# A change to a kernel

A Trainium2 kernel in raw Bass. Each change is traced through the code before it is run; then its result is given, and at the end why.

## The inputs

From the reference program:

~~~python
kernel_name = 'mk_conv_preact_d2_conv_nchw512_r2_d25f9b'
_drawn_inputs = setup_inputs
def setup_inputs(seed: int=0):
    np.random.seed(seed)
    _w = jnp.asarray
    def _rec_inputs():
        import jax
        import jax.numpy as jnp
        _gk = jax.random.key(seed)
        x = -0.0001546 + 1 * jax.random.normal(jax.random.fold_in(_gk, 1), (8, 256, 64, 64), jnp.float32)
        return x
    x = _rec_inputs()
    def _L0_conv_setup():
        import jax, jax.numpy as jnp
        import numpy as np
        WS = 8
        SHIFT = 4
        HEADS = 16
        key = jax.random.key(seed)
        k1, k2, k3 = jax.random.split(key, 3)
        x = jax.random.normal(k1, (16, 256, 64, 64), dtype=jnp.float32)
        w = jax.random.normal(k2, (HEADS, WS * WS, WS * WS), dtype=jnp.float32) * 0.02
        b = jax.random.normal(k3, (HEADS, WS * WS), dtype=jnp.float32) * 0.02
        return {'x': x, 'w': w, 'b': b}
    _L0_conv_all = _L0_conv_setup()
    _L0_conv_in = {k: v for k, v in _L0_conv_all.items() if k in ('w', 'b')}
    del _L0_conv_all
    def _L1_conv_setup():
        import jax, jax.numpy as jnp
        from jax import lax
        import numpy as np
        DIM = 8
        BN_EPS = 1e-05
        ATT_EPS = 1e-15
        key = jax.random.key(seed)
        ks = jax.random.split(key, 6)
        B, C, H, W = (2, 256, 64, 64)
        total_dim = 256
        c3 = 3 * total_dim
        x = jax.random.normal(ks[0], (B, C, H, W), dtype=jnp.float32)
        w_qkv = jax.random.normal(ks[1], (c3, C), dtype=jnp.float32) * 0.02
        w_dw = jax.random.normal(ks[2], (c3, 1, 5, 5), dtype=jnp.float32) * 0.05
        w_pw = jax.random.normal(ks[3], (c3, 8, 1, 1), dtype=jnp.float32) * 0.1
        w_proj = jax.random.normal(ks[4], (256, 2 * total_dim), dtype=jnp.float32) * 0.02
        bn_gamma = jnp.ones((256,), jnp.float32)
        bn_beta = jnp.zeros((256,), jnp.float32)
        bn_mean = jnp.zeros((256,), jnp.float32)
        bn_var = jnp.ones((256,), jnp.float32)
        return {'x': x, 'w_qkv': w_qkv, 'w_dw': w_dw, 'w_pw': w_pw, 'w_proj': w_proj, 'bn_gamma': bn_gamma, 'bn_beta': bn_beta, 'bn_mean': bn_mean, 'bn_var': bn_var}
    _L1_conv_all = _L1_conv_setup()
    _L1_conv_in = {k: v for k, v in _L1_conv_all.items() if k in ('w_qkv', 'w_dw', 'w_pw', 'w_proj', 'bn_gamma', 'bn_beta', 'bn_mean', 'bn_var')}
    del _L1_conv_all
    return {'x': x, 'L0_conv_w': _L0_conv_in['w'], 'L0_conv_b': _L0_conv_in['b'], 'L1_conv_w_qkv': _L1_conv_in['w_qkv'], 'L1_conv_w_dw': _L1_conv_in['w_dw'], 'L1_conv_w_pw': _L1_conv_in['w_pw'], 'L1_conv_w_proj': _L1_conv_in['w_proj'], 'L1_conv_bn_gamma': _L1_conv_in['bn_gamma'], 'L1_conv_bn_beta': _L1_conv_in['bn_beta'], 'L1_conv_bn_mean': _L1_conv_in['bn_mean'], 'L1_conv_bn_var': _L1_conv_in['bn_var']}
def setup_inputs(seed=0):
    import zlib
    import numpy as np
    out = dict(_drawn_inputs(seed))
    spreads = {'L1_conv_bn_gamma': (1.0, 0.6),
     'L1_conv_bn_beta': (0.0, 0.1),
     'L1_conv_bn_mean': (0.0, 0.1),
     'L1_conv_bn_var': (1.0, 0.6)}
    factors = {'L0_conv_b': 2.844,
     'L1_conv_w_qkv': 8.0,
     'L1_conv_w_dw': 8.0,
     'L1_conv_w_pw': 8.0,
     'L1_conv_w_proj': 8.0}
    for name, (base, spread) in spreads.items():
        noise = np.random.default_rng([zlib.crc32(name.encode()), seed]).standard_normal(out[name].shape)
        drawn = base * np.exp(spread * noise) if base else spread * noise
        out[name] = jnp.asarray(drawn.astype(out[name].dtype))
    for name, factor in factors.items():
        out[name] = (out[name] * factor).astype(out[name].dtype)
    return out
~~~

## The kernel

This version passes the check below. Parts that the changes do not touch are left out, as marked.

~~~python
from contextlib import ExitStack
import concourse.bass as bass
from concourse import mybir
F32 = mybir.dt.float32
F32R = mybir.dt.float32r
ALU = mybir.AluOpType
ACT = mybir.ActivationFunctionType
AX = mybir.AxisListType
P = 128
B, C, H, W = 8, 256, 64, 64
CT = C // P
GN_CH = 8
GN_EPS = 1e-5
WS, SHIFT, MIX_HEADS = 8, 4, 16
MIX_CH = C // MIX_HEADS
WIN_ROWS = (H + WS) // WS
# ... lines 17 to 19 left out
GROUPS = WIN_ROWS // WR
GP = WR * PAIRS
FILLS = (GP + 1) // 2
D = 8
AH = 32
HT = P // D
QT = 6
NB = 16
PBK = NB + 1
PN = PBK * PBK
NPH = 16
POS = NB * NB
TAP = 8
# ... lines 33 to 36 left out
def at_least(eng, sem, value):
    if isinstance(value, int) and value <= 0:
        return
    eng.wait_ge(sem, value)
class Own:
    def __init__(self, eng, start):
        self.eng, self.start = eng, start
    def wait_ge(self, sem, value):
        if not isinstance(value, int):
            self.eng.wait_ge(self.start, 1)
        self.eng.wait_ge(sem, value)
def over_image_pairs(eng, body):
    body(0, False)
    with eng.Fori(1, B // 2 - 1) as i:
        body(i, False)
    body(B // 2 - 1, True)
class Chain:
    def __init__(self, eng, sem):
        self.eng, self.sem, self.base, self.n = eng, sem, 0, 0
    def __call__(self, ins):
        self.n += 1
        ins.then_inc(self.sem, 1)
        self.eng.wait_ge(self.sem, self.base + self.n)
def norm_moments(dve, bst, x, pieces):
    for ct, k in pieces:
        last = dve.bn_stats(bst[:, ct, k, :], x[:, ct, 512 * k:512 * k + 512])
    return last
def norm_scale(dve, chain, b, T, mv, bst, stat_ps, sem):
# ... lines 65 to 68 left out
    def centre():
        chain.base, chain.n = NORM_CHAIN * b, 0
        dve.wait_ge(sem["group_sum"], 2 * b + 1)
        chain(dve.tensor_tensor(T["dm"][:, :], mv[:, :, 0], stat_ps[:, 0:2], ALU.subtract))
        chain(dve.tensor_tensor(T["sq"][:, :], T["dm"][:, :], T["dm"][:, :], ALU.mult))
        dve.tensor_tensor(T["vc"][:, :], T["sq"][:, :], mv[:, :, 1], ALU.add).then_inc(sem["moments"], 1)
    def variance():
        dve.wait_ge(sem["group_sum"], 2 * b + 2)
        dve.tensor_scalar(T["ve"][:, :], stat_ps[:, 2:4], GN_EPS, None, ALU.add).then_inc(sem["var"], 1)
    def scale():
# ... lines 79 to 85 left out
        dve.scalar_tensor_tensor(T["nb"][:, :], stat_ps[:, 0:2], -1.0, T["sc"][:, :], ALU.mult,
# ... lines 87 to 90 left out
def norm_group_sums(pe, b, T, mv, stat_ps, gavg, sem):
    def means():
        pe.wait_ge(sem["moments"], 2 * b + 1)
        pe.matmul(stat_ps[:, 0:2], gavg[:, :], mv[:, :, 0], start=True, stop=True).then_inc(sem["group_sum"], 1)
    def variances():
        pe.wait_ge(sem["moments"], 2 * b + 2)
        pe.matmul(stat_ps[:, 2:4], gavg[:, :], T["vc"][:, :], start=True, stop=True).then_inc(sem["group_sum"], 1)
    return means, variances
# ... lines 99 to 106 left out
def make_constants(nc, ctx, two_phases, K):
# ... lines 108 to 120 left out
    K["pw_loaded"], K["bn_loaded"] = (ctx.enter_context(nc.semaphore(n)) for n in ("pw_loaded", "bn_loaded"))
# ... lines 122 to 126 left out
    K["w_qkv"] = two_phases.enter_context(nc.sbuf_tensor("wq_raw", [P, QT, C], F32))
# ... lines 128 to 151 left out
def window_mixing(nc, K, x_in, w_mix, b_mix, w_qkv, w_dw, x1_dram, taps_dram):
    with ExitStack() as ctx:
        def sb(name, shape, dt=F32):
            return ctx.enter_context(nc.sbuf_tensor(name, shape, dt))
        def psum(name, shape):
            return ctx.enter_context(nc.psum_tensor(name, shape, F32))
        def sem(name):
            return ctx.enter_context(nc.semaphore(name))
        x = K["images"]
        xpad = sb("xpad", [P, CT, PAIRS, H + WS, 16])
        xT = sb("xT", [P, 2, GP, C])
        yT = sb("yT", [P, 2, GP, C])
        w_raw = sb("w_raw", [P, MIX_HEADS, P])
        wT = sb("wT", [P, MIX_HEADS, P])
        b_raw = sb("b_raw", [MIX_HEADS, WS * WS])
        b_wide = sb("b_wide", [MIX_HEADS, P])
        w_in = sb("w_in", [P, MIX_HEADS, WS * WS])
        dw = sb("dw", [P, QT, 25])
        flip = sb("flip", [P, 25])
        shifted = sb("shifted", [P, NPH, TAP * TAP])
        side = sb("side", [P, 2])
        bias = sb("mix_bias", [P, MIX_HEADS])
        bst = sb("mbst", [P, CT, 8, 6])
        mv = sb("mmv", [P, CT, 2])
        T, ns = norm_tiles(sb, sem, "m")
        def norm_of(b):
# ... lines 178 to 187 stand in the diff
        pad_zero = sem("pad_zero")
        dw_loaded, dw_laid, taps_out = sem("dw_loaded"), sem("dw_laid"), K["taps_out"]
        LOAD_ROWS = ((0, 16), (16, 40), (40, 64))
        STORE_ROWS = ((0, 20), (20, 44), (44, 64))
        x_loaded = [[sem(f"x_loaded{i}_{g}") for g in range(GROUPS)] for i in range(2)]
        x_stored = K["x_stored"]
        t_full, t_taken = sem("t_full"), sem("t_taken")
        m_full, m_taken = sem("m_full"), sem("m_taken")
        k_full, k_taken = sem("k_full"), sem("k_taken")
        xn_ready = sem("xn_ready")
        counted = sem("m_counted")
        N_T, N_M, N_K = GROUPS * FILLS, GROUPS * MIX_HEADS // 2, 3 * WIN_ROWS
        def load_matrices(eng, w):
            for r in range(WS):
                p0 = 16 * r + 8 * w
                eng.dma_start(w_in[p0:p0 + 8, :, :], w_mix[:, 8 * r:8 * r + 8, :].rearrange("h i j -> i h j"))\
                    .then_inc(w_loaded, 16)
        block = ctx.enter_context(nc.Block())
        @block.sync
        def _(sp):
            load_matrices(sp, 0)
            sp.dma_start(b_raw[:, :], b_mix[:, :]).then_inc(b_loaded, 16)
            for t in range(QT):
                src = w_qkv.rearrange("(h k c) i -> k h c i", k=3, c=D)[t // 2, HT * (t % 2):HT * (t % 2) + HT, :, :]
                sp.dma_start(K["w_qkv"][:, t, :], src).then_inc(K["wq_loaded"], 16)
                rows = w_dw.rearrange("(h k c) i y x -> k h c (i y x)", k=3, c=D)[t // 2, HT * (t % 2):HT * (t % 2) + HT, :, :]
                sp.dma_start(dw[:, t, :], rows).then_inc(dw_loaded, 16)
            def body(i, last):
                for par in range(2):
                    b = 2 * i + par
                    for g in range(GROUPS):
                        y0, y1 = STORE_ROWS[g]
                        sp.wait_ge(k_taken, N_K * b + 3 * WR * (g + 1))
                        sp.dma_start(x1_dram[b, :, W * y0:W * y1].rearrange("(t p) n -> p t n", p=P),
                                     x[par][:, :, W * y0:W * y1]).then_inc(x_stored[par][g], 16)
            over_image_pairs(sp, body)
# ... lines 224 to 261 left out
        def _(act):
            load_matrices(act, 1)
            act.wait_ge(b_loaded, 16)
            act.activation(b_wide[:, :].rearrange("h (r w c) -> h r w c", w=2, c=8),
                           b_raw[:, :].rearrange("h (r c) -> h r c", c=8).unsqueeze(2).broadcast_to([MIX_HEADS, WS, 2, WS]),
                           ACT.Copy).then_inc(b_ready, 1)
            act.wait_ge(b_turned, 1)
            act.activation(bias[:, :], k_ps[:, 0, 0:MIX_HEADS], ACT.Copy).then_inc(b_ready, 1)
            for f in range(MIX_HEADS // 4):
                act.wait_ge(w_turned, f + 1)
                act.activation(wT[:, 4 * f:4 * f + 4, :].rearrange("p h m -> p (h m)"), (t_ps, m_ps)[f // 2][:, f % 2, :],
                               ACT.Copy).then_inc(w_ready, 1)
            def normalise(b, par):
                act.wait_ge(ns["scale"], b + 1)
                at_least(act, t_full, N_T * b)
                for ct in range(CT):
                    for q0, q1, c0, c1 in ((0, 1, SHIFT, 16), (1, PAIRS - 1, 0, 16), (PAIRS - 1, PAIRS, 0, SHIFT)):
                        x0 = 16 * q0 + c0 - SHIFT
                        cols = (q1 - q0) * (c1 - c0)
                        src = x[par][:, ct, :].rearrange("p (h w) -> p h w", w=W)[:, :, x0:x0 + cols]\
                            .rearrange("p h (q c) -> p h q c", q=q1 - q0)
                        dst = xpad[:, ct, q0:q1, SHIFT:SHIFT + H, c0:c1].rearrange("p q h c -> p h q c")
                        last = act.activation(dst, src, ACT.Identity, bias=T["nb"][:, ct:ct + 1],
                                              scale=T["sc"][:, ct:ct + 1])
                last.then_inc(xn_ready, 1)
                act.wait_ge(xn_ready, b + 1)
                act.activation(T["used"][:, 0:1], T["sc"][:, 0:1], ACT.Copy).then_inc(ns["scaled"], 1)
            norm_std(act, 0, T, ns)
            act.wait_ge(pad_zero, 1)
            normalise(0, 0)
            def body(i, last_body):
                for par in range(2):
                    b = 2 * i + par
                    for g in range(GROUPS):
                        at_least(act, m_full, N_M * b + (MIX_HEADS // 2) * (g - 1))
                        for f in range(FILLS):
                            n = FILLS * g + f
# ... lines 299 to 305 stand in the diff
                        normalise(b + 1, 1 - par)
            over_image_pairs(act, body)
        @block.tensor
        def _(pe):
            pe.wait_ge(b_ready, 1)
            pe.wait_ge(K["const_done"], CONST_STEPS)
            pe.transpose(k_ps[:, 0, 0:MIX_HEADS], b_wide[:, :], K["ident"][0:MIX_HEADS, 0:MIX_HEADS]).then_inc(b_turned, 1)
            pe.wait_ge(w_zero, 3)
            for f in range(MIX_HEADS // 4):
                for j in range(4):
                    last = pe.transpose((t_ps, m_ps)[f // 2][:, f % 2, P * j:P * j + P], w_raw[:, 4 * f + j, :],
                                        K["ident"][:, :])
                last.then_inc(w_turned, 1)
            for link in norm_group_sums(pe, 0, T, mv, stat_ps, K["gavg"], ns):
                link()
            pe.wait_ge(w_ready, MIX_HEADS // 4)
# ... lines 322 to 333 stand in the diff
                for hp in range(MIX_HEADS // 2):
                    if hp in between:
                        between[hp]()
                    n = (MIX_HEADS // 2) * g + hp
                    if hp == 0:
                        pe.wait_ge(t_taken, N_T * b + FILLS * (g + 1))
                    at_least(pe, m_taken, N_M * b + n - 1)
                    for j in range(2):
                        h = 2 * hp + j
                        last = pe.matmul(m_ps[:, n % 2, j * GP * MIX_CH:(j + 1) * GP * MIX_CH], wT[:, h, :],
                                         xT[:, (g + par) % 2, :, MIX_CH * h:MIX_CH * h + MIX_CH],
                                         start=True, stop=True)
                    last.then_inc(m_full, 1)
            def turn_back(b, g, par, r):
                wy = WR * g + r
                pe.wait_ge(m_taken, N_M * b + (MIX_HEADS // 2) * (g + 1))
                for u in range(3):
                    at_least(pe, k_taken, N_K * b + 3 * wy + u - 2)
                    for q, ct in ([(q, u) for q in range(4)] if u < CT else [(4, 0), (4, 1)]):
                        o = P * q if u < CT else P * ct
                        last = pe.transpose(k_ps[:, u, o:o + P], yT[:, (g + par) % 2, PAIRS * r + q, P * ct:P * ct + P],
                                            K["ident"][:, :])
                    last.then_inc(k_full, 1)
            def body(i, last_body):
                for par in range(2):
                    b = 2 * i + par
                    pe.wait_ge(xn_ready, b + 1)
                    turn(b, 0)
                    turn(b, 1)
                    mix(b, 0, par)
                    turn(b, 2)
                    rows = {3 + 2 * r: (lambda r=r: turn_back(b, 0, par, r)) for r in range(WR)}
                    image, Tn, mvn, nsn = norm_of(b + 1)
                    means, variances = norm_group_sums(pe, image, Tn, mvn, stat_ps, K["gavg"], nsn)
                    rows.update({2: means, 4: variances})
                    mix(b, 1, par, rows)
                    mix(b, 2, par, {2 + 2 * r: (lambda r=r: turn_back(b, 1, par, r)) for r in range(WR)})
                    for r in range(WR):
                        turn_back(b, 2, par, r)
            over_image_pairs(pe, body)
        @block.vector
        def _(dve):
            chain = Chain(dve, ns["chain"])
            PIECES = [[(ct, k) for ct in range(CT) for k in range(W * y0 // 512, W * y1 // 512)] for y0, y1 in LOAD_ROWS]
            def moments(b, par, i, g, parts=None):
                if (parts is None or parts[0] == 0) and not (isinstance(b, int) and b == B):
                    dve.wait_ge(x_loaded[par][g], 16 * (i + 1))
                pieces = PIECES[g] if parts is None else [PIECES[g][k] for k in parts]
                last = norm_moments(dve, bst, x[par], pieces)
                if pieces[-1] == PIECES[g][-1]:
                    last.then_inc(counted, 1)
                if g == GROUPS - 1:
                    dve.wait_ge(counted, GROUPS * (b + 1))
                    dve.tensor_copy(T["t1"][:, 0:1], K["ident"][:, 0:1])
            moments(0, 0, 0, 0)
            moments(0, 0, 0, 1)
            dve.wait_ge(K["const_done"], CONST_STEPS)
            dve.tensor_reduce(side[:, :], K["gmask"][:, :].rearrange("p (a w c) -> p w a c", w=2, c=8)[:, :, :, 0],
                              AX.X, ALU.add).then_inc(w_zero, 1)
            dve.wait_ge(w_zero, 1)
            dve.wait_ge(w_loaded, 16 * 2 * WS)
# ... lines 395 to 399 left out
            for link in norm_scale(dve, chain, 0, T, mv, bst, stat_ps, ns):
# ... lines 401 to 415 left out
            def add_row(b, g, par, r):
# ... lines 417 to 423 left out
                for u in range(3):
                    dve.wait_ge(k_full, N_K * b + 3 * wy + u + 1)
                    if u < CT:
                        quad = k_ps[:, u, :].rearrange("p (q r c) -> p r q c", q=4, c=16)
# ... lines 428 to 431 left out
                    else:
                        right = img[:, :, y0:y1, 60:64]
                        edge = k_ps[:, u, 0:CT * P].rearrange("p (t r c) -> p t r c", t=CT, c=16)
                        last = dve.tensor_tensor(right, right, edge[:, :, r0:r1, 0:SHIFT], ALU.add)
                    last.then_inc(k_taken, 1)
            def body(i, last_body):
                for par in range(2):
# ... lines 439 to 444 left out
                    start, centre, variance, scale = norm_scale(dve, Chain(dve, nsn["chain"]), image, Tn, mvn, bst, stat_ps, nsn)
                    start()
                    between = {2: centre, 4: variance, 6: scale}
                    between.update({3 + 2 * r: (lambda r=r: add_row(b, 0, par, r)) for r in range(WR)})
# ... lines 449 to 453 left out
def projections(nc, K, x1_dram, qkv_dram, w_pw, bn_in, taps_dram, sorted_dram):
    with ExitStack() as ctx:
        def sb(name, shape, dt=F32):
            return ctx.enter_context(nc.sbuf_tensor(name, shape, dt))
        def psum(name, shape):
            return ctx.enter_context(nc.psum_tensor(name, shape, F32))
# ... lines 460 to 479 left out
        o_ps = psum("o_ps", [P, 3, 512])
        t_ps = psum("pt_ps", [P, 2, 512])
        vk_ps = psum("vk_ps", [P, 2, 512])
        stat_ps = psum("pstat_ps", [P, 4])
# ... lines 484 to 511 left out
        def _(sp):
            for t in range(QT):
                rows = w_pw.rearrange("(h k o) c y x -> k h o (c y x)", k=3, o=D)[t // 2, HT * (t % 2):HT * (t % 2) + HT, :, :]
                sp.dma_start(K["pw_raw"][:, t, :], rows).then_inc(K["pw_loaded"], 16)
            with nc.allow_non_contiguous_dma(reason="256 values each"):
                for n, v in bn_in.items():
                    sp.dma_start(K["bn"][n][:, :], v.rearrange("(t p) -> p t", p=P)).then_inc(K["bn_loaded"], 16)
            sp.wait_ge(K["taps_out"], 16 * QT)
            for p in range(NPH):
                src = taps_dram.rearrange("t (h c) p n -> p c (t h) n", c=D)[p, :, :, :]
                sp.dma_start(sorted_dram[D * p:D * p + D, :, :], src).then_inc(K["taps_sorted"], 16)
            for par in range(2):
                for g in range(GROUPS):
                    sp.wait_ge(K["x_stored"][par][g], 16 * (B // 2))
            own = Own(sp, w_loaded)
            def body(i, last):
                for par in range(2):
                    b = 2 * i + par
                    for n in range(NCH):
# ... lines 531 to 533 left out
                        for t in (2, 4, 3, 5):
                            sp.dma_start(qkv_dram[P * t:P * t + P, p0:p0 + 2, image(i, par), :], stage[:, c, t, :, :])\
# ... lines 536 to 538 left out
                        for t in (0, 1):
                            sp.dma_start(qkv_dram[P * t:P * t + P, p0:p0 + 2, image(i, par), :], stage[:, c, t, :, :])\
                                .then_inc(stored[c], 16)
            over_image_pairs(sp, body)
        def stage_free(eng, b, n):
            at_least(eng, stored[place(n)], 16 * QT * (2 * b + uses(n)))
# ... lines 545 to 562 left out
        def _(act):
            for f in range(3):
                act.wait_ge(w_turned, f + 1)
                act.activation(wh[:, :, P * 2 * f:P * 2 * f + 2 * P], t_ps[:, f % 2, :].rearrange("p (c m) -> p c m", c=CT),
                               ACT.Copy).then_inc(w_split, 1)
                act.wait_ge(w_split, 2 * f + 2)
            def split(b, n, par):
                if n == 0:
                    act.wait_ge(ns["scale"], b + 1)
                at_least(act, xl_ready, NCH * b + n - 1)
                py, px = n // 2, 2 * (n % 2)
                for ct in range(CT):
                    src = x1[par][:, ct, :].rearrange("p (y py x px) -> p py px y x", py=4, x=NB, px=4)[:, py, px:px + 2, :, :]
                    last = act.activation(dense(xn[:, n % 2, ct, :]), src, ACT.Identity, bias=T["nb"][:, ct:ct + 1],
                                          scale=T["sc"][:, ct:ct + 1])
                last.then_inc(xn_ready, 1)
                act.wait_ge(xn_ready, NCH * b + n + 1)
                if n == NCH - 1:
                    act.activation(T["used"][:, 0:1], T["nb"][:, 0:1], ACT.Copy).then_inc(ns["scaled"], 1)
                at_least(act, o_full, QT * (NCH * b + n - 1))
                act.activation(xh[:, n % 2, :, :], xn[:, n % 2, :, :], ACT.Copy).then_inc(xh_ready, 1)
            def body(i, last_body):
                for par in range(2):
                    b = 2 * i + par
                    split(b, 0, par)
                    for n in range(NCH):
                        if n + 1 < NCH:
                            split(b, n + 1, par)
                        o0 = QT * (NCH * b + n)
                        def key(u):
# ... lines 593 to 596 left out
                            act.activation(kv[:, n % 2, 2 * u, :], o_ps[:, (2 * u) % 3, :], ACT.Copy).then_inc(kv_ready, 1)
                        def turned(u):
                            act.wait_ge(t_full, 4 * (NCH * b + n) + 2 * u + 1)
                            at_least(act, vk_full, NCH * b + n)
                            act.activation(kT[:, u, :, :].rearrange("p a c -> p (a c)"), t_ps[:, 0, :], ACT.Relu)\
# ... lines 602 to 609 left out
                        act.activation(inside(0, n), dense(o_ps[:, 1, :]), ACT.Copy).then_inc(q_ready, 1)
# ... lines 611 to 621 left out
        def _(pe):
            pe.wait_ge(w_loaded, 16 * QT)
            for f in range(3):
                at_least(pe, w_split, 2 * (f - 1))
                for ct in range(CT):
                    for j in range(2):
                        last = pe.transpose(t_ps[:, f % 2, P * (2 * ct + j):P * (2 * ct + j) + P],
# ... lines 629 to 654 left out
            def turn(b, n, u):
# ... lines 656 to 659 left out
                for s in range(2):
                    for a in range(4):
                        last = pe.transpose(t_ps[:, s, P * a:P * a + P], kv[:, n % 2, 2 * u + s, P * a:P * a + P],
# ... lines 663 to 674 left out
            def body(i, last_body):
                for par in range(2):
                    b = 2 * i + par
                    for n in range(NCH):
# ... lines 679 to 689 left out
                        if n == 6 and not (last_body and par == 1):
                            for link in norm_group_sums(pe, b + 1, T, mv, stat_ps, K["gavg"], ns):
# ... lines 692 to 694 left out
        def _(dve):
            chain = Chain(dve, ns["chain"])
            for f in range(3):
                dve.wait_ge(w_split, 2 * f + 1)
                hi = wh[:, :, P * 2 * f:P * 2 * f + 2 * P]
                dve.tensor_tensor(wl[:, :, P * 2 * f:P * 2 * f + 2 * P], t_ps[:, f % 2, :].rearrange("p (c m) -> p c m", c=CT),
                                  hi.bitcast(F32), ALU.subtract).then_inc(w_split, 1)
# ... lines 702 to 709 left out
            def scale(b):
                for link in norm_scale(dve, chain, b, T, mv, bst, stat_ps, ns):
# ... lines 712 to 714 left out
            def split(b, n):
                dve.wait_ge(xh_ready, NCH * b + n + 1)
                dve.tensor_tensor(xl[:, n % 2, :, :], xn[:, n % 2, :, :], xh[:, n % 2, :, :].bitcast(F32),
                                  ALU.subtract).then_inc(xl_ready, 1)
            def body(i, last_body):
                for par in range(2):
# ... lines 721 to 723 left out
                    split(b, 0)
                    for n in range(NCH):
                        if n + 1 < NCH:
                            split(b, n + 1)
# ... lines 728 to 731 left out
                        for u in range(2):
# ... lines 733 to 738 left out
                            dve.tensor_copy(vT[:, u, :, 0:P], t_ps[:, 1, :].rearrange("p (a c) -> p a c", a=4))\
# ... lines 740 to 756 left out
def over_head_pairs(eng, body):
    body(0, False)
    with eng.Fori(1, AH // 2 - 1) as i:
        body(i, False)
    body(AH // 2 - 1, True)
def convolved_heads(nc, K, w_proj, sorted_dram, qkv_dram, yq_dram):
    with ExitStack() as ctx:
        def sb(name, shape, dt=F32):
            return ctx.enter_context(nc.sbuf_tensor(name, shape, dt))
        def psum(name, shape):
            return ctx.enter_context(nc.psum_tensor(name, shape, F32))
# ... lines 768 to 770 left out
        TT = TAP * TAP
        taps = sb("taps", [P, QT * HT, TT])
# ... lines 773 to 781 left out
        raw = [sb(f"raw{i}", [P, 3, 2 * PN]) for i in range(2)]
        dh = [sb(f"dh{i}", [P, 3, 2 * PN], F32R) for i in range(2)]
        dl = [sb(f"dl{i}", [P, 3, 2 * PN], F32R) for i in range(2)]
        qy = sb("qy", [P, 2, 512])
        ky = sb("ky", [P, 512])
        vy = sb("vy", [P, 512])
        kT = sb("ykT", [P, 4, P])
        vT = sb("yvT", [P, 4, VW])
        diag = sb("diag", [P, 2, P])
        sums = sb("sums", [P, AH, B, D + 1])
        c_ps = psum("c_ps", [P, 2, 512])
        kt_ps, vt_ps = psum("kt_ps", [P, 512]), psum("vt_ps", [P, 512])
        vk_ps = psum("yvk_ps", [P, 512])
        s_ps = psum("s_ps", [P, 2, 512])
        pw_loaded, taps_loaded = K["pw_loaded"], [sem(f"taps_loaded{i}") for i in range(2)]
        pr_loaded, std_in, std_out, bn_link = sem("pr_loaded"), sem("bn_var"), sem("bn_std"), sem("bn_chain")
        pr_scaled, pr_turned, pr_ready = sem("pr_scaled"), sem("pr_turned"), sem("pr_ready")
        init, turned, pw_ready = sem("init"), sem("pw_turned"), sem("pw_ready")
        raw_loaded = [sem(f"raw_loaded{i}") for i in range(2)]
        hi_ready, lo_ready = sem("hi_ready"), sem("lo_ready")
        w_prod, w_hi, w_lo = sem("w_prod"), sem("w_hi"), sem("w_lo")
        c_full, q_out, k_out, v_out = sem("c_full"), sem("q_out"), sem("k_out"), sem("v_out")
        kt_full, vt_full = sem("kt_full"), sem("vt_full")
        k_taken, v_taken = sem("yk_taken"), sem("yv_taken")
        vk_full, diag_ready = sem("yvk_full"), sem("diag_ready")
        summed, s_full, s_taken = sem("summed"), sem("s_full"), sem("s_taken")
        stored = [sem(f"yq_stored{i}") for i in range(2)]
# ... lines 809 to 814 stand in the diff
                    yield hp, 2 * i + hp, j, 2 * STEPS * i + STEPS * hp + j
        @block.sync
# ... lines 817 to 826 stand in the diff
                own.wait_ge(q_out, s + 1)
                sp.dma_start(yq_v[h, :, :, 2 * POS * j:2 * POS * j + 2 * POS], qy[:, j % 2, :]).then_inc(stored[j % 2], 16)
            def body(i, last):
                for hp, h, j, s in steps_of(i):
                    if not isinstance(s, int) or s >= 2:
                        own.wait_ge(hi_ready, s - 1)
                        own.wait_ge(lo_ready, s - 1)
                    for k in range(3):
                        sp.dma_start(raw[j % 2][:, k, :], qkv_v[k, h, :, :, 2 * PN * j:2 * PN * j + 2 * PN])\
                            .then_inc(raw_loaded[j % 2], 16)
                    if not isinstance(s, int) or s >= 3:
                        store(h if j == STEPS - 1 else h - 1, (j + 1) % STEPS, s - 3)
            over_head_pairs(sp, body)
            for j in range(1, STEPS):
                store(AH - 1, j, STEPS * (AH - 1) + j)
            for c in range(2):
                sp.wait_ge(stored[c], 16 * STEPS * AH // 2)
        @block.gpsimd
        def _(pool):
            pool.dma_start(pr_raw[:, :, :], w_proj.rearrange("(t p) k -> p t k", p=P)).then_inc(pr_loaded, 16)
            def weights_low(h, par):
                pool.wait_ge(w_hi, h + 1)
                at_least(pool, c_full, 3 * STEPS * (h - 1))
                pool.tensor_tensor(wl[par][:, :, :], wprod[:, :, :, :].rearrange("p k a o -> p k (a o)"),
                                   wh[par][:, :, :].bitcast(F32), ALU.subtract).then_inc(w_lo, 1)
            def split(s, j):
# ... lines 853 to 860 stand in the diff
                    if not (end and j == STEPS - 1):
                        split(s + 1, j + 1)
                    if j == 2 and not end:
                        weights_low(h + 1, 1 - hp)
            over_head_pairs(pool, body)
        @block.scalar
        def _(act):
            act.wait_ge(pw_loaded, 16 * QT)
            act.activation(pw_rep[:, :, :, :], pw_raw[:, :, :].unsqueeze(2).broadcast_to([P, QT, NPH, D]), ACT.Copy)\
                .then_inc(pw_ready, 1)
            act.wait_ge(turned, 1)
            act.activation(pw[:, 0:4 * HT, :].rearrange("p g o -> p (g o)"), c_ps[:, 0, :], ACT.Copy).then_inc(pw_ready, 1)
            act.activation(pw[:, 4 * HT:6 * HT, :].rearrange("p g o -> p (g o)"), c_ps[:, 1, 0:2 * P], ACT.Copy)\
                .then_inc(pw_ready, 1)
            act.wait_ge(std_in, 1)
            act.activation(bn["std"][:, :], bn["ve"][:, :], ACT.Sqrt).then_inc(std_out, 1)
            act.wait_ge(pr_turned, 1)
            act.activation(K["projT"][:, :, :].rearrange("p k c -> p (k c)"), s_ps[:, :, :].rearrange("p a n -> p (a n)"),
                           ACT.Copy).then_inc(pr_ready, 1)
            act.wait_ge(pr_turned, 2)
            act.activation(K["spread"][:, :, :].rearrange("p t c -> p (t c)"), kt_ps[:, :], ACT.Copy).then_inc(pr_ready, 1)
            def weights_high(h, par):
                act.wait_ge(w_prod, h + 1)
                at_least(act, c_full, 3 * STEPS * (h - 1))
                act.activation(wh[par][:, :, :], wprod[:, :, :, :].rearrange("p k a o -> p k (a o)"), ACT.Copy)\
                    .then_inc(w_hi, 1)
            def split(s, j, use):
                act.wait_ge(raw_loaded[j % 2], 48 * use)
                at_least(act, c_full, 3 * (s - 1))
                act.activation(dh[j % 2][:, :, :], raw[j % 2][:, :, :], ACT.Copy).then_inc(hi_ready, 1)
            split(0, 0, 1)
            weights_high(0, 0)
            def body(i, last):
                for hp, h, j, s in steps_of(i):
                    end = last and hp == 1
                    if not (end and j == STEPS - 1):
                        split(s + 1, j + 1, 4 * i + 2 * hp + (j + 1) // 2 + 1)
# ... lines 898 to 907 left out
                    act.activation(kT[:, :, :].rearrange("p a c -> p (a c)"), kt_ps[:, :], ACT.Copy).then_inc(k_taken, 1)
            over_head_pairs(act, body)
        @block.tensor
        def _(pe):
# ... lines 912 to 918 left out
            for kt in range(KT):
                for o in range(CT):
                    n0 = C * (kt % 2) + P * o
# ... lines 922 to 929 left out
            def convolve(s, j, par, kind):
                if kind == 0:
                    pe.wait_ge(lo_ready, s + 1)
# ... lines 933 to 939 left out
                for dy in range(2):
                    for dx in range(2):
                        o = (1 - dx) * 4 * TAP * D + (1 - dy) * P
                        for w, d in ((wh, dh), (wl, dh), (wh, dl)):
# ... lines 944 to 954 left out
            def sum_vk(s):
# ... lines 956 to 958 left out
                for b in range(2):
                    for half in range(2):
                        a = 2 * b + half
                        last = pe.matmul(vk_ps[:, VW * b:VW * b + VW], kT[:, a, :], vT[:, a, :],
                                         start=(half == 0), stop=(half == 1))
# ... lines 964 to 988 left out
        def _(dve):
# ... lines 990 to 1002 left out
            chain(dve.tensor_tensor(bn["shift"][:, :], bn["beta"][:, :], bn["std"][:, :], ALU.subtract))
# ... lines 1004 to 1012 left out
                    last = dve.tensor_copy(pick[:, t, c, HT * t:HT * t + HT], heads)
            last.then_inc(pr_scaled, 1)
            dve.wait_ge(pw_ready, 3)
            dve.wait_ge(taps_loaded[0], 16)
            def weights(h):
                at_least(dve, w_lo, h)
                at_least(dve, w_hi, h)
                tv = taps[:, :, :].rearrange("p (k h) n -> p k h n", k=3)[:, :, bass.ds(h, 1), :]
                pv = pw[:, :, :].rearrange("p (k h) o -> p k h o", k=3)[:, :, bass.ds(h, 1), :]
                tv = tv.rearrange("p k a n -> p k (a n)").unsqueeze(3).broadcast_to([P, 3, TT, D])
                pv = pv.broadcast_to([P, 3, TT, D])
                dve.tensor_tensor(wprod[:, :, :, :], tv, pv, ALU.mult).then_inc(w_prod, 1)
            def turned(s):
                dve.wait_ge(vt_full, s + 1)
                at_least(dve, vk_full, s)
                dve.tensor_copy(vT[:, :, 0:P], vt_ps[:, :].rearrange("p (a c) -> p a c", a=4)).then_inc(v_taken, 1)
            def keep_diagonal(h, j, s):
                at = sums[:, bass.ds(h, 1), 2 * j:2 * j + 2, :]
                prod = vk_ps[:, 0:2 * VW].rearrange("p (b n) -> p b n", b=2)
                dve.wait_ge(vk_full, s + 1)
                dve.tensor_tensor(diag[:, :, :], prod[:, :, 0:P], K["gmask"][:, :].unsqueeze(1).broadcast_to([P, 2, P]),
                                  ALU.mult).then_inc(diag_ready, 1)
                dve.tensor_copy(at[:, :, :, D:D + 1], prod[:, :, P:VW].unsqueeze(1)).then_inc(diag_ready, 1)
                dve.wait_ge(diag_ready, 2 * s + 1)
# ... lines 1037 to 1042 stand in the diff
                    end = last and hp == 1
                    if not isinstance(s, int) or s >= 1:
                        turned(s - 1)
                        keep_diagonal(h if j else h - 1, (j - 1) % STEPS, s - 1)
                    if j == 1 and not end:
                        weights(h + 1)
                    dve.wait_ge(c_full, 3 * s + 3)
                    at_least(dve, vt_full, s)
                    dve.tensor_copy(vy[:, :], c_ps[:, j % 2, :]).then_inc(v_out, 1)
            over_head_pairs(dve, body)
            s = AH * STEPS - 1
            turned(s)
            keep_diagonal(AH - 1, STEPS - 1, s)
            for n in range(AH // 4):
                dve.wait_ge(s_full, n + 1)
                dve.tensor_tensor(sums[:, 4 * n:4 * n + 4, :, :].rearrange("p h b n -> p h (b n)"),
                                  s_ps[:, n % 2, 0:4 * B * (D + 1)].rearrange("p (h n) -> p h n", h=4),
                                  heads[:, 4 * n % HT:4 * n % HT + 4].unsqueeze(2).broadcast_to([P, 4, B * (D + 1)]), ALU.mult)\
                    .then_inc(s_taken, 1)
            dve.wait_ge(s_taken, AH // 4)
            for t in range(2):
                dve.tensor_reduce(K["vk"][:, 2 + t, :, :].rearrange("p b n -> p (b n)"),
                                  sums[:, HT * t:HT * t + HT, :, :].rearrange("p h b n -> p (b n) h"), AX.X, ALU.add)
def output(nc, K, x1_dram, qkv_dram, yq_dram, out_dram):
    with ExitStack() as ctx:
        def sb(name, shape, dt=F32):
            return ctx.enter_context(nc.sbuf_tensor(name, shape, dt))
        def psum(name, shape):
            return ctx.enter_context(nc.psum_tensor(name, shape, F32))
# ... lines 1072 to 1074 left out
        HEADS = KT * HT
# ... lines 1076 to 1079 left out
        fh = [sb(f"fh{i}", [P, KT, C], F32R) for i in range(2)]
        fl = [sb(f"fl{i}", [P, KT, C], F32R) for i in range(2)]
# ... lines 1082 to 1089 left out
        den_ps = psum("oden_ps", [P, 512])
        bc_ps = psum("bc_ps", [P, 2, 512])
        z_ps = psum("z_ps", [P, 2, 2, 512])
        f_ps = psum("f_ps", [P, 512])
# ... lines 1094 to 1112 left out
        def load_q(eng, b, n):
            p0 = 4 * ((n // 2 + 2) % 4) + 2 * ((n + 1) % 2)
            for t in range(2):
                eng.dma_start(q_in[:, n % 4, t, :], qkv_dram[P * t:P * t + P, p0:p0 + 2, b, :])\
                    .then_inc(q_loaded[n % 4], 16)
        @block.sync
        def _(sp):
            own = Own(sp, K["taps_out"])
            def load(b, par):
                sp.dma_start(x1[par][:, :, :], x1_dram[b, :, :].rearrange("(t p) n -> p t n", p=P))\
                    .then_inc(x_loaded[par], 16)
            sp.wait_ge(y_loaded[1], 32)
            load(0, 0)
            def body(i, last_body):
                for par in range(2):
# ... lines 1128 to 1134 left out
                    sp.dma_start(out_dram[b, :, :].rearrange("(t p) n -> p t n", p=P), x1[par][:, :, :])\
                        .then_inc(x_stored[par], 16)
            over_image_pairs(sp, body)
            for par in range(2):
                sp.wait_ge(x_stored[par], 16 * (B // 2))
        @block.gpsimd
        def _(pool):
            def low(k, r):
                pool.wait_ge(qh_ready, 2 * k + 1)
                pool.tensor_tensor(ql[:, r % 2, 0:2, :], q[:, r, 0:2, :], qh[:, r % 2, 0:2, :].bitcast(F32), ALU.subtract)\
# ... lines 1145 to 1179 left out
        def _(act):
# ... lines 1181 to 1190 left out
            def high(k, r, half):
                act.wait_ge(q_scaled, 2 * k + half + 1)
                at_least(act, z_full, 2 * (k - 1))
                act.activation(qh[:, r % 2, 2 * half:2 * half + 2, :], q[:, r, 2 * half:2 * half + 2, :], ACT.Copy)\
                    .then_inc(qh_ready, 1)
            def rec_high(g, r):
                act.wait_ge(rec_ready, 2 * g + 2)
                at_least(act, bc_full, 4 * (g - 1))
                act.activation(rh[:, r, :], rec[:, :], ACT.Copy).then_inc(rh_ready, 1)
            def vk_out(b):
                act.wait_ge(vk_turned, b + 1)
                act.activation(vkT[:, :, :].rearrange("p t c -> p (t c)"), f_ps[:, :], ACT.Copy).then_inc(vkT_ready, 1)
            def fold_high(b, par, half):
                act.wait_ge(f_full, 2 * b + half + 1)
                at_least(act, z_full, 2 * NCH * (b - 1))
                act.activation(fh[par][:, 2 * half:2 * half + 2, :].rearrange("p t c -> p (t c)"), f_ps[:, :], ACT.Copy)\
# ... lines 1207 to 1252 left out
        def _(pe):
# ... lines 1254 to 1260 left out
            def fold(b, half):
                pe.wait_ge(vkT_ready, b + 1)
                at_least(pe, fh_ready, 2 * b + half)
                at_least(pe, fl_ready, 2 * b + half)
                for t in range(2):
                    last = pe.matmul(f_ps[:, C * t:C * t + C], vkT[:, 2 * half + t, :], projT[:, 2 * half + t, :],
# ... lines 1267 to 1281 left out
            def to_channels(k, c, r, half):
                at_least(pe, q_scaled, 2 * k + half)
                rows = slice(HEADS * c, HEADS * c + HEADS)
                for t in range(2):
                    for m, half_of in enumerate((rh, rl)):
                        last = pe.matmul(bc_ps[:, t, :], spread[rows, 2 * half + t, :], half_of[rows, r, :],
# ... lines 1288 to 1344 left out
        def _(dve):
# ... lines 1346 to 1360 left out
            def fold_low(b, par, half):
                dve.wait_ge(fh_ready, 2 * b + half + 1)
                dve.tensor_tensor(fl[par][:, 2 * half:2 * half + 2, :].rearrange("p t c -> p (t c)"), f_ps[:, :],
                                  fh[par][:, 2 * half:2 * half + 2, :].rearrange("p t c -> p (t c)").bitcast(F32),
                                  ALU.subtract).then_inc(fl_ready, 1)
            def reciprocals(g, half):
                if half == 0:
                    dve.wait_ge(den_full, 2 * g + 2)
                    at_least(dve, rh_ready, g)
                n = slice(256 * half, 256 * half + 256)
                dve.tensor_scalar(rec[:, n], den_ps[:, n], ATT_EPS, None, ALU.add).then_inc(den_taken, 1)
                dve.wait_ge(den_taken, 2 * g + half + 1)
                dve.reciprocal(rec[:, n], rec[:, n]).then_inc(rec_ready, 1)
            def rec_low(g, r):
                dve.wait_ge(rh_ready, g + 1)
                dve.tensor_tensor(rl[:, r, :], rec[:, :], rh[:, r, :].bitcast(F32), ALU.subtract).then_inc(rl_ready, 1)
            def scale(k, r, half):
                dve.wait_ge(bc_full, 2 * k + half + 1)
                dve.tensor_tensor(q[:, r, 2 * half:2 * half + 2, :], q[:, r, 2 * half:2 * half + 2, :], bc_ps[:, :, :], ALU.mult)\
                    .then_inc(q_scaled, 1)
            def low(k, r):
                dve.wait_ge(qh_ready, 2 * k + 2)
                dve.tensor_tensor(ql[:, r % 2, 2:4, :], q[:, r, 2:4, :], qh[:, r % 2, 2:4, :].bitcast(F32), ALU.subtract)\
# ... lines 1384 to 1426 left out
def build(nc, a, out, scratch):
    with ExitStack() as ctx:
# ... lines 1429 to 1431 left out
        window_mixing(nc, K, a["x"], a["L0_conv_w"], a["L0_conv_b"], a["L1_conv_w_qkv"], a["L1_conv_w_dw"],
                      scratch["x1"], scratch["taps"])
        projections(nc, K, scratch["x1"], scratch["qkv"], a["L1_conv_w_pw"],
                    {"gamma": a["L1_conv_bn_gamma"], "beta": a["L1_conv_bn_beta"], "mean": a["L1_conv_bn_mean"],
                     "var": a["L1_conv_bn_var"]}, scratch["taps"], scratch["taps_sorted"])
        two_phases.close()
        K["projT"] = ctx.enter_context(nc.sbuf_tensor("projT", [P, KT, C], F32))
# ... lines 1439 to 1443 left out
def kernel(**inputs):
# ... lines 1445 to 1453 left out
    out = nc.dram_tensor("out_0", (B, C, H, W), F32, kind="ExternalOutput").ap()
    scratch = {
        "x1": nc.dram_tensor("x1_scratch", (B, C, H * W), F32, kind="Internal").ap(),
        "qkv": nc.dram_tensor("qkv_scratch", (3 * C, NPH, B, PN), F32, kind="Internal").ap(),
        "yq": nc.dram_tensor("yq_scratch", (C, NPH, B, POS), F32, kind="Internal").ap(),
        "taps_sorted": nc.dram_tensor("tap_sorted", (P, QT * HT, TAP * TAP), F32, kind="Internal").ap(),
        "taps": nc.dram_tensor("tap_scratch", (QT, P, NPH, TAP * TAP), F32, kind="Internal").ap(),
# ... lines 1461 to 1464 left out
~~~

## The check

Each version is built for the chip and then run in the instruction-level simulator with its race detector on. The run must end, and the outputs must be finite and agree with the reference within bounds. A version can fail by a data race, a semaphore race, a deadlock, NaN or inf, wrong values, a read of memory that it has not written, or a refusal by the build. The simulator fills memory that was never written with NaN and refuses most reads of bytes that still belong to an earlier tile.

## Change 1, to the kernel above

~~~diff
--- before.py
+++ after.py
@@ -178,10 +178,10 @@
             if isinstance(b, int) and b == B:
                 return 0, K["p_norm"][0], K["p_mv"], K["p_norm"][1]
             return b, T, mv, ns
-        t_ps = psum("t_ps", [P, 2, 512])
+        t_ps = psum("t_ps", [P, 3, 512])
         m_ps = psum("m_ps", [P, 2, 512])
         k_ps = psum("k_ps", [P, 3, 512])
-        stat_ps = psum("mstat_ps", [P, 4])
+        stat_ps = k_ps[:, 2, 508:512]
         w_loaded, w_zero, b_loaded, b_ready = sem("w_loaded"), sem("w_zero"), sem("b_loaded"), sem("b_ready")
         b_turned = sem("b_turned")
         w_turned, w_ready = sem("w_turned"), sem("w_ready")
@@ -299,7 +299,7 @@
                             np_ = min(2, GP - 2 * f)
                             act.wait_ge(t_full, N_T * b + n + 1)
                             act.activation(xT[:, (g + par) % 2, 2 * f:2 * f + np_, :].rearrange("p a c -> p (a c)"),
-                                           t_ps[:, n % 2, 0:np_ * C], ACT.Copy).then_inc(t_taken, 1)
+                                           t_ps[:, n % 3, 0:np_ * C], ACT.Copy).then_inc(t_taken, 1)
                     image, Tn, _, nsn = norm_of(b + 1)
                     norm_std(act, image, Tn, nsn)
                     if not (last_body and par == 1):
@@ -322,12 +322,12 @@
             def turn(b, g):
                 for f in range(FILLS):
                     n = FILLS * g + f
-                    at_least(pe, t_taken, N_T * b + n - 1)
+                    at_least(pe, t_taken, N_T * b + n - 2)
                     for a in range(2 * f, min(2 * f + 2, GP)):
                         wy, q = WR * g + a // PAIRS, a % PAIRS
                         for ct in range(CT):
                             o = (a - 2 * f) * C + ct * P
-                            last = pe.transpose(t_ps[:, n % 2, o:o + P],
+                            last = pe.transpose(t_ps[:, n % 3, o:o + P],
                                                 xpad[:, ct, q, WS * wy:WS * wy + WS, :].rearrange("p r c -> p (r c)"), K["ident"][:, :])
                     last.then_inc(t_full, 1)
             def mix(b, g, par, between={}):
@@ -809,6 +809,10 @@
         qkv_v = qkv_dram.rearrange("(k h c) p b n -> k h p c (b n)", k=3, c=D)
         yq_v = yq_dram.rearrange("(h d) p b n -> h p d (b n)", d=D)
         block = ctx.enter_context(nc.Block())
+        def load_taps(eng, half):
+            eng.dma_start(taps[:, :, :].rearrange("p (k a h) n -> p k a (h n)", k=3, a=2)[:, :, half, :],
+                          sorted_dram.rearrange("p (k a h) n -> p k a (h n)", k=3, a=2)[:, :, half, :])\
+                .then_inc(taps_loaded[half], 16)
         def steps_of(i):
             for hp in range(2):
                 for j in range(STEPS):
@@ -817,10 +821,7 @@
         def _(sp):
             own = Own(sp, pr_loaded)
             sp.wait_ge(K["taps_sorted"], 16 * NPH)
-            for half in range(2):
-                sp.dma_start(taps[:, :, :].rearrange("p (k a h) n -> p k a (h n)", k=3, a=2)[:, :, half, :],
-                             sorted_dram.rearrange("p (k a h) n -> p k a (h n)", k=3, a=2)[:, :, half, :])\
-                    .then_inc(taps_loaded[half], 16)
+            load_taps(sp, 0)
             for c in range(4):
                 sp.wait_ge(K["qkv_stored"][c], 16 * QT * 2 * B)
             def store(h, j, s):
@@ -853,8 +854,10 @@
                 pool.wait_ge(hi_ready, s + 1)
                 pool.tensor_tensor(dl[j % 2][:, :, :], raw[j % 2][:, :, :], dh[j % 2][:, :, :].bitcast(F32), ALU.subtract)\
                     .then_inc(lo_ready, 1)
-            split(0, 0)
+            pool.wait_ge(raw_loaded[0], 48)
+            load_taps(pool, 1)
             weights_low(0, 0)
+            pool.wait_ge(lo_ready, 1)
             def body(i, last):
                 for hp, h, j, s in steps_of(i):
                     end = last and hp == 1
@@ -1037,6 +1040,8 @@
                 dve.tensor_reduce(at[:, :, :, 0:D], diag[:, :, :].rearrange("p b (a d) -> p b d a", d=D).unsqueeze(1),
                                   AX.X, ALU.add).then_inc(summed, 1)
             weights(0)
+            dve.wait_ge(hi_ready, 1)
+            dve.tensor_tensor(dl[0][:, :, :], raw[0][:, :, :], dh[0][:, :, :].bitcast(F32), ALU.subtract).then_inc(lo_ready, 1)
             dve.wait_ge(taps_loaded[1], 16)
             def body(i, last):
                 for hp, h, j, s in steps_of(i):
~~~

### Trace

1. The hunks, in order.
- Hunk 1: `t_ps` grows from 2 to 3 banks. `stat_ps` stops being its own PSUM tensor and becomes `k_ps[:, 2, 508:512]`.
- Hunk 2: ScalarE evacuates `t_ps[:, n % 3, ...]` into `xT`; `t_full`, `t_taken` unchanged.
- Hunk 3: `turn` writes `t_ps[:, n % 3]` and waits `t_taken >= N_T * b + n - 2`.
- Hunk 4: new helper `load_taps(eng, half)`, touching `taps`, `sorted_dram`, `taps_loaded[half]`.
- Hunk 5: SP loads only half 0.
- Hunk 6: GpSimd drops `split(0, 0)`, waits `raw_loaded[0] >= 48`, loads half 1, and waits `lo_ready >= 1` after `weights_low(0, 0)`.
- Hunk 7: VectorE writes `dl[0]` for step 0 and increments `lo_ready`.

2. PSUM space. Before: 2 + 2 + 3 + 1 = 8 banks. After: 3 + 2 + 3 = 8 banks of 2 KiB, 16 KiB per partition, the whole PSUM. It fits.

3. Constants. WIN_ROWS = 72 // 8 = 9. `turn(b, 0..2)` and three `LOAD_ROWS` give GROUPS = 3, so WR = 3. The definition of PAIRS is left out; `q` running to 4 gives PAIRS = 5. GP = 15, FILLS = 8, N_T = 24, N_M = 24, N_K = 27.

4. The ring of three. Does a fill overwrite a bank not yet evacuated? Since 24 % 3 = 0, the bank is continuous across images. Global fill m waits `t_taken >= m - 2`, so fills 0..m-3 are evacuated, and m-3 is the last user of bank m % 3. Fill 3 (bank 0) waits for 1. Fill 24 (b = 1, n = 0, bank 0) waits for 22, covering fill 21 in bank 0. Fill 191 (bank 2) waits for 189, covering fill 188. Fills 0..2 follow `pe.wait_ge(w_ready, 4)`, which covers the weight reads of banks 0 and 1. ScalarE reads bank n % 3 after `t_full >= N_T * b + n + 1`. The ring holds.

5. Users of `k_ps` bank 2. `turn_back` with u = 2 writes `k_ps[:, 2, 0:256]` on all 128 partitions. `add_row` with u = 2 reads `k_ps[:, u, 0:CT * P]` on VectorE. The statistics now sit in columns 508..511 of that bank: `means` writes 508:510, `variances` writes 510:512, `centre` and `scale` read 508:510, `variance` reads 510:512. The bytes are disjoint. The Trainium skill, "PSUM — Partial Sum Buffer", states that a TensorE write and a VectorE read in one bank and quadrant collide even at disjoint columns. The question is therefore whether every such pair is ordered. The written-bits do no harm to values: each matmul has `start=True, stop=True` and the clear leaves data alone.

6. Image 0, before the loop. The two matmuls and the `norm_scale` links alternate through `moments` and `group_sum`. `means` writes, `centre` reads after `group_sum >= 1`, `variances` waits `moments >= 2`. The first `turn_back` is behind `xn_ready >= 1`, which follows `ns["scale"]`. This part is ordered.

7. TensorE order in `mix(b, 1, par, rows)`, with rows {2: means, 3: turn_back r0, 4: variances, 5: turn_back r1, 7: turn_back r2}: hp0, hp1, `means`, hp2, `turn_back(r0)`, hp3, `variances`, hp4, `turn_back(r1)`, and so on. VectorE's `between` is {2: centre, 3: add_row r0, 4: variance, 5: add_row r1, 6: scale, 7: add_row r2}. The VectorE mixing loop that runs these is left out, so the `m_taken` count at which each link runs is not visible.

8. Pair A: `centre` reading bank 2 against `turn_back(b, 0, par, 0)` u = 2. For b = 0, wy = 0, the waits are `m_taken >= 8` and `at_least(pe, k_taken, 0 + 0 + 2 - 2)`, which is 0 and is skipped. The preceding matmul hp2 has n = 10 and waits `m_taken >= 9`, the evacuation of group 1's hp0. TensorE has waited for nothing that `centre` produces: `moments >= 2b + 2` is only awaited in `variances`, later. `centre` starts on `group_sum >= 3`, as soon as `means` ends. TensorE then runs hp2 and the ten transposes of the row, the last two into bank 2. If `between[2]` runs before the hp2 evacuation, as on TensorE, `m_taken >= 9` is two evacuations short of covering it. No printed wait orders this pair.

9. Pair B: `variances` writing bank 2 against `add_row(b, 0, par, 0)` u = 2 reading it. `variances` waits only `sem["moments"] >= 2 * b + 2`, raised by the last instruction of `centre`, which comes before `add_row` r0 on VectorE. For b = 0 the read is signalled by `k_taken` reaching 3. TensorE's last `k_taken` wait before `variances` was for 0. Matmul hp3 (n = 11) waits `m_taken >= 10`, the evacuation of hp1, earlier than key 3. So the matmul into 510:512 is free to run while VectorE reads 0:256 of the same bank. For b = 3 the numbers are 81 awaited against 84 needed, and for b = 7, 189 against 192. The gap repeats on every image.

10. Pair C: `turn_back` r1, u = 2, waits `k_taken >= 27b + 3`, which orders it after the r0 edge read. `variance` comes after that read on VectorE and reads 510:512; matmul hp4 waits `m_taken >= 11` only. `scale` at key 6 meets `turn_back` r2 in the same manner: `k_taken >= 27b + 6` comes from `add_row` r1, before `scale`. Both remain unordered as well. With `stat_ps` in a bank of its own, none of these pairs shared a bank.

11. Taps load on GpSimd. `sorted_dram` is complete at `taps_sorted >= 256`, which SP awaits before issuing the `raw` loads. GpSimd waits `raw_loaded[0] >= 48`, the full count of three DMAs. The next DMAs on `raw_loaded[0]` (s = 2) wait `lo_ready >= 1`. That increment comes from VectorE now and does not pass through GpSimd's wait. So SP can issue loads that push `raw_loaded[0]` past 48 without order to GpSimd's wait at 48, unless a chain closes it. VectorE's `dl[0]` write needs `hi_ready >= 1` and `weights(0)`, neither involving that wait. The value 48 is still first reached by the three DMAs of s = 0, since `hi_ready >= 1` follows ScalarE's wait on 48. The wait is unambiguous. Both operands are float32 in DRAM and SBUF, and the halves of `taps` are disjoint.

12. VectorE's split. It reads `raw[0]` and `dh[0]` after `hi_ready >= 1`, which follows `raw_loaded[0] >= 48`. Three SBUF operands start at partition 0; `projections` already writes hi/lo pairs by the same VectorE instruction. `lo_ready` now has two producers, but GpSimd waits for 1 before its `split(1, 1)` raises it to 2. Cycle check: `weights(0)` raises `w_prod`, ScalarE's `split(0, 0, 1)` precedes `weights_high(0, 0)`, and GpSimd issues half 1 before waiting on `w_hi`. `taps_loaded[1]` arrives without depending on VectorE. `weights(0)` reads head 0, in half 0. No deadlock arises.

13. Weighing. Space, the ring of three and the third-phase moves close. The aliasing of `stat_ps` into `k_ps` bank 2 leaves TensorE writes and VectorE reads of one bank unordered in steps 8 to 10, first at image 0 during `mix(0, 1, ...)`. The missing order is structural and recurs on every image; only the left-out VectorE loop or a detector tracking bytes alone could spare it. The forecast is a PSUM bank conflict, reported as a data race.

Verdict before the run: it fails with a data race (chance of passing: 14 in 100).

### Result

The version failed with a data race.

~~~text
PsumBankConflict: PSUM bank conflict (core 0): PE WRITE(k_ps) and the earlier DVE READ(k_ps) both use PSUM bank 7, partitions 0-31, and nothing orders them: the earlier instruction is DVE instruction #62 and engine PE is only synchronized with DVE instructions through #60.
Prior Instruction I-3458 : DVE TensorTensor wait:S[m_group_sum]>=3 out=[dt.float32@m_dm_set:[[2, 128], [1, 2]]] in=[dt.float32@mmv_set:[[4, 128], [2, 2]], dt.float32@k_ps_set+1532:[[1536, 128], [1, 2]]] op=AluOpType.subtract  update:S[m_chain]++1
Current Instruction I-1369 :  PE Matmult out=[dt.float32@k_ps_set+1024:[[1536, 128], [1, 128]]] in=[dt.float32@ident_set:[[128, 128], [1, 128]], dt.float32@yT_set+1024:[[7680, 128], [1, 128]]] start_tensor_calc=True stop_tensor_calc=True is_transpose=True tile_size=(128, 128) tile_position=(0, 0) 
~~~

## Trying a fix

Step 8 found this pair: DVE #62 is `centre`, reading `k_ps` offset 1532 after `m_group_sum` 3; the PE write at 1024 from `yT` 1024 is row 0's first edge transpose. PE knows DVE only through #60. Steps 9 and 10 name the siblings, mended together.

~~~diff
--- before.py
+++ after.py
@@ -363,8 +363,15 @@
                     mix(b, 0, par)
                     turn(b, 2)
-                    rows = {3 + 2 * r: (lambda r=r: turn_back(b, 0, par, r)) for r in range(WR)}
                     image, Tn, mvn, nsn = norm_of(b + 1)
                     means, variances = norm_group_sums(pe, image, Tn, mvn, stat_ps, K["gavg"], nsn)
-                    rows.update({2: means, 4: variances})
+                    stat_read = ((nsn["moments"], 2 * image + 2), (nsn["var"], image + 1), (nsn["scale"], image + 1))
+                    def sums_after(taken, link):
+                        at_least(pe, k_taken, taken)
+                        link()
+                    def row_after(r):
+                        pe.wait_ge(*stat_read[r])
+                        turn_back(b, 0, par, r)
+                    rows = {3 + 2 * r: (lambda r=r: row_after(r)) for r in range(WR)}
+                    rows.update({2: lambda: sums_after(N_K * b, means), 4: lambda: sums_after(N_K * b + 3, variances)})
                     mix(b, 1, par, rows)
                     mix(b, 2, par, {2 + 2 * r: (lambda r=r: turn_back(b, 1, par, r)) for r in range(WR)})
~~~

Each row's transposes now follow `centre`, `variance` or `scale`, and both statistics matmuls follow the last edge read, so bank 2 alternates by semaphore. Each awaited VectorE link needs only TensorE work already issued. The main risk is `scale`: its left-out lines, with `norm_std`, must not depend on later TensorE work, and its semaphore must rise once per image. PSUM stays at 8 banks. The moved taps load in the third phase is still unproven by a run. Chance of passing: 82 in 100.

The patched version passed the check.

The pass confirms that the added waits order what the detector tracks in bank 2 and bring no deadlock; the patched version was not run on a chip. It cures the fault and keeps the change whole. The waits stand before a whole row, so they also hold back the transposes for u = 0 and 1, which do not write bank 2; inside `turn_back`, before u = 2, they would order bank 2 as well (not run). That the rise of `scale` follows the last statistics read rests on left-out lines. No run tested one wait alone.

## Why change 1 failed

The rule is in the Trainium skill, "PSUM — Partial Sum Buffer": a TensorE write and a VectorE read in one bank and quadrant must be ordered even at disjoint columns. Before the change `stat_ps` had its own bank, so no wait between the statistics and the edge rows was needed. On a chip an overlap in time gives status 1004 and mostly wrong reads (not run).

The trace in hindsight. Step 8 decided it, and it holds. In steps 8 and 9 the b of the `moments` wait is the image whose statistics are computed, one ahead of the loop's b (at b = 7, `norm_of` gives image 0 with the semaphores of `K["p_norm"]` instead), so at the loop's b = 0 the wait is for 4. Step 3 inferred PAIRS and WR; the `yT` row of 7680 = 2 × 15 × 256 confirms GP = 15. Steps 7 to 10 rested on the left-out VectorE loop. The message shows that this loop does not order the pair of step 8 and that for PSUM the detector compares banks and partition ranges, not only bytes. No run showed the pairs of steps 9 and 10 as faults by themselves: the patched version adds waits for them together with the first. The code of steps 4, 11 and 12 stands unchanged in the patched version, which passes the simulator.

To carry over. When a small PSUM tensor is moved into spare columns of another tensor's bank, list every access to that bank by each engine and find what orders each cross-engine pair that shares a 32-partition quadrant, pairs across loop iterations included. Disjoint columns give no protection.
